# A change to a kernel

A Trainium2 kernel in raw Bass. Each change is traced through the code before it is run; then its result is given, and at the end why.

## The inputs

From the reference program:

~~~python
kernel_name = 'mk_gnn_resnorm_d1_gnn_r8_849a8b'
_drawn_inputs = setup_inputs
def setup_inputs(seed: int=0):
    np.random.seed(seed)
    _w = jnp.asarray
    def _rec_inputs():
        import jax
        import jax.numpy as jnp
        _gk = jax.random.key(seed)
        x = -0.0005121 + 1.001 * jax.random.normal(jax.random.fold_in(_gk, 1), (12500, 32), jnp.float32)
        src = jax.random.randint(jax.random.fold_in(_gk, 2), (400000,), 0, 12500, jnp.int32)
        dst = jax.random.randint(jax.random.fold_in(_gk, 3), (400000,), 0, 12500, jnp.int32)
        _o = jnp.argsort(dst, stable=True)
        src = src[_o]
        dst = dst[_o]
        edge_attr_32 = -9.77346e-05 + 0.999888 * jax.random.normal(jax.random.fold_in(_gk, 12), (400000, 32), jnp.float32)
        return (x, src, dst, edge_attr_32)
    x, src, dst, edge_attr_32 = _rec_inputs()
    def _L0_gnn_setup():
        import jax, jax.numpy as jnp
        import numpy as np
        N_NODES = 12500
        N_EDGES = 200000
        D = 32
        key = jax.random.key(seed)
        k1, k2, k3, k4, k5 = jax.random.split(key, 5)
        node_inputs = jax.random.normal(k1, (N_NODES, D), dtype=jnp.float32)
        edge_inputs = jax.random.normal(k2, (N_EDGES, D), dtype=jnp.float32)
        src = jax.random.randint(k3, (N_EDGES,), 0, N_NODES, dtype=jnp.int32)
        dst = jax.random.randint(k4, (N_EDGES,), 0, N_NODES, dtype=jnp.int32)
        lim = 1.0 / np.sqrt(D)
        W = jax.random.uniform(k5, (D, D), minval=-lim, maxval=lim, dtype=jnp.float32)
        b = jnp.zeros((D,), dtype=jnp.float32)
        eps = jnp.zeros((1,), dtype=jnp.float32)
        return {'node_inputs': node_inputs, 'edge_inputs': edge_inputs, 'src': src, 'dst': dst, 'W': W, 'b': b, 'eps': eps}
    _L0_gnn_all = _L0_gnn_setup()
    _L0_gnn_in = {k: v for k, v in _L0_gnn_all.items() if k in ('W', 'b', 'eps')}
    del _L0_gnn_all
    return {'x': x, 'src': src, 'dst': dst, 'edge_attr_32': edge_attr_32, 'L0_gnn_W': _L0_gnn_in['W'], 'L0_gnn_b': _L0_gnn_in['b'], 'L0_gnn_eps': _L0_gnn_in['eps']}
def setup_inputs(seed=0):
    import zlib
    import numpy as np
    out = dict(_drawn_inputs(seed))
    spreads = {'L0_gnn_b': (0.0, 0.708)}
    factors = {}
    for name, (base, spread) in spreads.items():
        noise = np.random.default_rng([zlib.crc32(name.encode()), seed]).standard_normal(out[name].shape)
        drawn = base * np.exp(spread * noise) if base else spread * noise
        out[name] = jnp.asarray(drawn.astype(out[name].dtype))
    for name, factor in factors.items():
        out[name] = (out[name] * factor).astype(out[name].dtype)
    return out
~~~

## The kernel

This version passes the check below. Parts that the changes do not touch are left out, as marked.

~~~python
import concourse.bass as bass
from concourse import mybir
from collections import namedtuple
from contextlib import ExitStack
Step = namedtuple("Step", "s u inside turns")
P = 128
PARTS = 3
def gnn_kernel(nc, x, src, dst, edge, weight, bias, eps, out):
    F32, I32, BF16 = mybir.dt.float32, mybir.dt.int32, mybir.dt.bfloat16
    F16, U16 = mybir.dt.float16, mybir.dt.uint16
    ALU, ACT, AX = mybir.AluOpType, mybir.ActivationFunctionType, mybir.AxisListType
    NODES, D = x.shape
    EDGES = src.shape[0]
    LOOK = 7
    POOLED = 7
    TILES = LOOK + POOLED
    SHORT = EDGES // P % TILES
    BATCH, FIRST = P * TILES, P * SHORT
    ROWS = (EDGES - FIRST) // BATCH
    BATCHES = ROWS + 1
    RING = 4
    ROW = TILES * D
    EVEN = 32
    BUCKETS = EVEN
    SUBS = NODES // (P * EVEN)
    SPLIT = SUBS * P * EVEN
    REST = NODES - SPLIT
    KEPT = -(-REST // EVEN)
    HALF = P // 2
    CAP = HALF - KEPT
    SLOTS = BUCKETS * CAP
    COLS = P * LOOK
    SIDE = P // D
    GROUPS = EVEN // 2
    KEYS = GROUPS // SIDE
    BLOCKS = (SUBS + 1) * EVEN
    FOUND = SIDE * D
    FOUND_BANK = 512 // FOUND
    RUN = 2 * CAP
    DVE_SUBS = SUBS - 1
    DVE_KEYS = KEYS - 2
    WINDOW = 40
    WINDOWS = -(-NODES // WINDOW)
    PAD = NODES + WINDOW
    FOUND_PARTS = PARTS * D
    SUMS = P - D
    SPANS = 2
    CLEARS = 4
    EARLY = 16
    HEAD, FROM, TO = 4, -3, ROWS + 3
    ROUNDS = (ROWS - 3 - HEAD) // RING
    TAIL = HEAD + ROUNDS * RING
    NP = 125
    NT = NODES // NP
    TGROUP = 4
    OGROUP = 4
    ROUNDS_OUT = [(0, NT // SIDE % OGROUP)] + [(t, OGROUP) for t in range(NT % (OGROUP * SIDE), NT, OGROUP * SIDE)]
    LN_EPS = 1e-5
    ZRING = 4
    assert SHORT <= POOLED and WINDOW <= P
    assert EDGES == FIRST + BATCH * ROWS and SHORT > 0 and PAD % CLEARS == 0 and ROUNDS > 0
    assert 0 < REST % EVEN and REST < P * 2 and D == EVEN and SLOTS % RUN == 0 and RUN <= P
    assert NODES == NP * NT and NT % TGROUP == 0 and NT % SIDE == 0 and NT // SIDE % OGROUP > 0 and SPANS * D <= SUMS
    def spans(values):
        batches = values[FIRST:].rearrange("(b e) -> b e", e=BATCH)
        return (batches[:, 0:P * POOLED].rearrange("b (p j) -> b p j", j=POOLED),
                batches[:, P * POOLED:BATCH].rearrange("b (p j) -> b p j", j=LOOK))
# ... lines 68 to 75 left out
    edge_first = edge[0:FIRST, :].rearrange("(p j) f -> p (j f)", j=SHORT)
    x_v = x.rearrange("(p t) f -> p t f", t=NT)
    x_even = x[0:SPLIT, :].rearrange("(j k b) f -> k j (b f)", k=P, b=EVEN)
    out_v = out.rearrange("(p t) f -> p t f", t=NT)
    slot_dram = nc.dram_tensor("slot_dram", [RING, SLOTS], F16, kind="Internal").ap()
    key_dram = nc.dram_tensor("key_dram", [RING, COLS], F16, kind="Internal").ap()
    ctx = ExitStack()
    with ctx:
        def sb(name, shape, dt=F32):
            return ctx.enter_context(nc.sbuf_tensor(name, shape, dt))
        def ps(name, cols=512):
            return ctx.enter_context(nc.psum_tensor(name, [P, cols], F32))
        def sem(name):
            return ctx.enter_context(nc.semaphore(name))
        index = [sb(f"index{s}", [P, POOLED], I32) for s in range(RING)]
        rows_all = sb("rows_all", [P, RING * POOLED * D])
        msg = [sb(f"msg{s}", [P, max(ROW, OGROUP * NP)]) for s in range(RING)]
# ... lines 93 to 96 left out
        oh2 = sb("oh2", [P, KEYS, COLS], BF16)
        slots = sb("slots", [P, 2, SLOTS], F16)
        keys = sb("keys", [P, RING, COLS], F16)
        table = sb("table", [P, PARTS, GROUPS, D], BF16)
# ... lines 101 to 103 left out
        side = sb("side", [P, ROWS, LOOK], F16)
        ob = sb("ob", [P, LOOK, BUCKETS], F16)
        counts = sb("counts", [P, LOOK, BUCKETS], F16)
        rank = sb("rank", [P, LOOK], F16)
        rank_max = sb("rank_max", [P, LOOK], F16)
        key = sb("key", [P, 2, LOOK], F16)
        in_slot = sb("in_slot", [P, LOOK, CAP], F16)
        placed = sb("placed", [P, LOOK, BUCKETS], F16)
        slot_row = sb("slot_row", [BUCKETS, 2, CAP], F16)
        mask = sb("mask", [P, 2, LOOK, SIDE], F16)
        picked = sb("picked", [P, LOOK, D])
        rel = sb("rel", [P, BATCHES, TILES], F16)
        base_f = sb("base_f", [1, BATCHES + ROWS])
        iota = sb("iota", [P, P], F16)
        lane_blocks = sb("lane_blocks", [P, KEYS, P], F16)
        kept_rows = sb("kept_rows", [P, HALF], BF16)
        x_sb = sb("x_sb", [NP, NT, D])
# ... lines 121 to 123 left out
        before = sb("before", [P, P], F16)
# ... lines 125 to 150 left out
        found = ps("found", 2 * 512)
        ranks = ps("ranks")
        win = ps("win")
        oh1 = oh1_store[:, 0:SUBS * SLOTS].rearrange("p (j c) -> p j c", j=SUBS)
        x_stage = oh1_store[:, :].bitcast(F32).rearrange("p (c f) -> p c f", f=D)
        kept_stage = slots[0:KEPT, :, :].rearrange("p s c -> p (s c)").bitcast(F32)[:, 0:EVEN * D].rearrange("p (b f) -> p b f", f=D)
        y_sb = x_sb
        src_sb = oh2[:, :, :].rearrange("p b c -> p (b c)").bitcast(I32)[:, 0:ROWS * LOOK].rearrange("p (b t) -> p b t", t=LOOK)
        keys_i = keys[:, :, :].rearrange("p s c -> p (s c)").bitcast(I32)
        iota_i = keys_i[:, 0:P]
        lanes_i = keys_i[:, P:P + KEYS]
        bits = keys_i[:, P + KEYS:P + KEYS + ROWS * LOOK]
        xT = [found[:, 0:512], found[:, 512:1024]]
        zT = l1
        z = [found[:, 0:512], found[:, 512:1024], ranks, win]
        zT_sb = msg
        sq_v = oh1_store[:, :].bitcast(F32)
        rows = [rows_all[:, s * POOLED * D:(s + 1) * POOLED * D] for s in range(RING)]
        far_rows = rows_all[:, 0:ROW]
        rank_ps = ranks[:, 0:LOOK * BUCKETS].rearrange("p (t b) -> p t b", b=BUCKETS)
        slot_ps = ranks[0:BUCKETS, 384:384 + CAP]
        rank_iota = ranks[:, 448:448 + CAP]
        win_iota = win[:, 512 - WINDOW:512]
        index_loaded = [sem(f"index_loaded{s}") for s in range(RING)]
        edges_loaded = [sem(f"edges_loaded{s}") for s in range(RING)]
        rows_gathered = [sem(f"rows_gathered{s}") for s in range(RING)]
        gathers_started = sem("gathers_started")
        sums_ready = sem("sums_ready")
        relu_ready = sem("relu_ready")
        onehot_ready = sem("onehot_ready")
        win_ready = sem("win_ready")
# ... lines 182 to 199 left out
        keys_squared = sem("keys_squared")
        oh2_act_ready = sem("oh2_act_ready")
        l1_ready = sem("l1_ready")
        table_ready = sem("table_ready")
        oh2_ready = sem("oh2_ready")
        blocks_looked = sem("blocks_looked")
        mask_ready = sem("mask_ready")
        picked_ready = sem("picked_ready")
        early_loaded = sem("early_loaded")
        src_loaded = sem("src_loaded")
        sources_described = sem("sources_described")
        dst_loaded = sem("dst_loaded")
        x_loaded = sem("x_loaded")
        zeros_ready = sem("zeros_ready")
# ... lines 214 to 252 left out
        def steps(eng, step, body=RING):
            def at(s, inside, turns):
                step(Step(s=s, u=(s if isinstance(s, int) else inside - 1) % RING, inside=inside > 0, turns=turns))
            for s in range(FROM, HEAD):
                at(s, 0, s // RING)
            with eng.Fori(0, ROUNDS * RING // body) as i:
                for u in range(body):
                    at(i * body + (HEAD + u), 1 + u, i + HEAD // body)
            for s in range(TAIL, TO):
                at(s, 0, s // RING)
        def has(st, ahead, count):
            return st.inside or 0 <= st.s + ahead < count
        def slot_of(st, ahead, n):
            return (st.u + ahead) % n
        def uses(st, ahead):
            return st.turns + (st.u + ahead) // RING
        def pair_uses(st, ahead):
            return st.turns * 2 + (st.u + ahead) // 2
        def tiles_of(m):
            return SHORT if isinstance(m, int) and m == 0 else TILES
        def row_of(m):
            return (m - 1) % BATCHES if isinstance(m, int) else m - 1
        def wait_count(eng, semaphore, count):
            if not (isinstance(count, int) and count <= 0):
                eng.wait_ge(semaphore, count)
        def messages(slot, n):
            return msg[slot][:, 0:n * D].rearrange("p (j f) -> p j f", f=D)
        def spans_of(n):
            return [range(0, min(n, POOLED)), range(POOLED, n)][:1 if n <= POOLED else SPANS]
        def gathered(slot, use):
            return use * (16 * POOLED) + (16 * SHORT if slot == 0 else 16 * POOLED)
        def edges_in(slot, use):
            return use * (16 * SPANS) + (16 if slot == 0 else 16 * SPANS)
        def of_row(store, row):
            return store[:, bass.ds(row, 1), :].rearrange("p o t -> p (o t)")
        def each(values, tiles, n):
            return values.rearrange("p (t o) -> p t o", o=1).to_broadcast([P, tiles, n])
        def count_up(store, tiles, n):
            return store[:, 0:n].rearrange("p (o c) -> p o c", o=1).to_broadcast([P, tiles, n])
        def lanes_of(b, times, n):
            return lane_blocks[:, b:b + 1, 0:n].to_broadcast([P, times, n])
        def win_sums(g):
            return win[g * D:(g + 1) * D, 0:WINDOW]
        def l1_of(g):
            k = g % SIDE
            return l1[g // SIDE][:, k * FOUND_PARTS:(k + 1) * FOUND_PARTS]
        aggX_v = aggX[:, 0:NODES].rearrange("f (p t) -> f t p", t=NT)
        def xT_group(g):
            return xT[g % 2][0:D, 0:TGROUP * NP].rearrange("f (t p) -> f t p", p=NP)
        def z_round(v, per):
            return v.rearrange("p (i r f) -> p i r f", i=per, f=D)
        def z_of(k):
            return z[k % ZRING][0:NP, 0:ROUNDS_OUT[k][1] * P]
        def sq_of(k):
            return sq_v[0:NP, (k % ZRING) * 512:(k % ZRING) * 512 + ROUNDS_OUT[k][1] * P]
        def one(ap3, b):
            return ap3[bass.ds(b, 1), :, :].rearrange("o p f -> (o p) f")
        @block.sync
        def _(sp):
# ... lines 312 to 320 left out
            sp.dma_start(src_sb[:, EARLY:ROWS, :], src_looked_p[:, EARLY:ROWS, :]).then_inc(src_loaded, 16)
            sp.dma_start(dst_sb[:, 0:ROWS, 0:POOLED], dst_spans[0].rearrange("b p j -> p b j")).then_inc(dst_loaded, 16)
            sp.dma_start(dst_sb[:, 0:ROWS, POOLED:TILES], dst_spans[1].rearrange("b p j -> p b j")).then_inc(dst_loaded, 16)
            sp.dma_start(dst_sb[:, ROWS, 0:SHORT], dst_first).then_inc(dst_loaded, 16)
            def load_index(st):
                if has(st, 4, BATCHES) and not (isinstance(st.s, int) and st.s + 4 < RING):
                    slot, use = slot_of(st, 4, RING), uses(st, 4)
                    sp.wait_ge(rows_gathered[slot], gathered(slot, use - 1))
                    sp.dma_start(index[slot][:, :], one(src_pooled, st.s + 3)).then_inc(index_loaded[slot], 16)
            def load_edges(st):
                if has(st, 3, BATCHES):
                    b, slot = st.s + 3, slot_of(st, 3, RING)
                    if not (isinstance(b, int) and b < RING):
                        sp.wait_ge(relu_ready, b - RING + 1)
                    if isinstance(b, int) and b == 0:
                        sp.dma_start(msg[0][:, 0:SHORT * D], edge_first).then_inc(edges_loaded[0], 16)
                    else:
                        sp.dma_start(msg[slot][:, 0:POOLED * D], one(edge_spans[0], b - 1)).then_inc(edges_loaded[slot], 16)
                        sp.dma_start(msg[slot][:, POOLED * D:ROW], one(edge_spans[1], b - 1)).then_inc(edges_loaded[slot], 16)
            def spread_keys(st):
                if has(st, 2, ROWS):
                    r, two, four = st.s + 2, slot_of(st, 2, 2), slot_of(st, 2, RING)
                    sp.wait_ge(key_ready, r + 1)
                    sp.dma_start(key_dram[four].rearrange("(p t) -> p t", t=LOOK), key[:, two, :]).then_inc(key_written, 16)
            def spread_slots(st):
                if has(st, 2, ROWS):
                    r, two, four = st.s + 2, slot_of(st, 2, 2), slot_of(st, 2, RING)
                    sp.wait_ge(slots_copied, r + 1)
                    sp.dma_start(slot_dram[four].rearrange("(b c) -> b c", c=CAP), slot_row[:, two, :]).then_inc(slots_written, 16)
                    sp.wait_ge(key_written, (r + 1) * 16)
                    sp.dma_start(keys[:, four, :], key_dram[four:four + 1, :].to_broadcast([P, COLS])).then_inc(keys_loaded[four], 16)
                    sp.wait_ge(slots_written, (r + 1) * 16)
                    if isinstance(r, int) and r == 0:
                        sp.wait_ge(xparts_ready, 1)
                    sp.dma_start(slots[:, two, :], slot_dram[four:four + 1, :].to_broadcast([P, SLOTS])).then_inc(slots_loaded[two], 16)
            def step(st):
                spread_keys(st)
                load_edges(st)
                spread_slots(st)
                load_index(st)
# ... lines 361 to 363 left out
            with sp.If(reach >= 1):
                sp.wait_ge(far_added, 1)
                sp.dma_start(far_index[:, 0:SHORT], src_first).then_inc(far_loaded, 16)
                sp.dma_start(far_dst[:, 0:SHORT], dst_first).then_inc(far_loaded, 16)
                sp.dma_start(msg[0][:, 0:SHORT * D], edge_first).then_inc(far_loaded, 16)
                with sp.Fori(0, ROWS) as row:
                    sp.wait_ge(far_added, row * WINDOWS + (WINDOWS + 1))
                    sp.dma_start(far_index[:, 0:POOLED], one(src_pooled, row)).then_inc(far_loaded, 16)
                    sp.dma_start(far_index[:, POOLED:TILES], one(src_looked, row)).then_inc(far_loaded, 16)
                    sp.dma_start(far_dst[:, 0:POOLED], one(dst_spans[0], row)).then_inc(far_loaded, 16)
                    sp.dma_start(far_dst[:, POOLED:TILES], one(dst_spans[1], row)).then_inc(far_loaded, 16)
                    sp.dma_start(msg[0][:, 0:POOLED * D], one(edge_spans[0], row)).then_inc(far_loaded, 16)
                    sp.dma_start(msg[0][:, POOLED * D:ROW], one(edge_spans[1], row)).then_inc(far_loaded, 16)
            for k, (t0, per) in enumerate(ROUNDS_OUT):
                t = slice(t0, t0 + per * SIDE)
# ... lines 379 to 385 left out
            def gather_tile(to, indices, j, done):
                pool.indirect_dma_start(to, None, x, bass.IndirectOffsetOnAxis(indices[:, j:j + 1], 0)).then_inc(done, 16)
            def gather(st):
                if has(st, 3, BATCHES):
                    b, slot, use = st.s + 3, slot_of(st, 3, RING), uses(st, 3)
                    if not (isinstance(b, int) and b < RING):
                        pool.wait_ge(sums_ready, b - RING + 1)
                    pool.wait_ge(index_loaded[slot], use * 16 + 16)
                    pool.sem_inc(gathers_started, 1)
                    for j in range(SHORT if isinstance(b, int) and b == 0 else POOLED):
                        gather_tile(rows[slot][:, j * D:(j + 1) * D], index[slot], j, rows_gathered[slot])
# ... lines 397 to 409 left out
        def _(dve):
            own_steps = [0]
            def own(ins):
                own_steps[0] += 1
                ins.then_inc(setup_step, 1)
                dve.wait_ge(setup_step, own_steps[0])
# ... lines 416 to 421 left out
            nc.vector.memset(rank_max[:, :].bitcast(U16), 0)
            nc.vector.memset(rel[:, ROWS, :].bitcast(U16), 0).then_inc(ones_ready, 1)
            dve.wait_ge(iota_ready, 2)
            nc.vector.tensor_copy(iota[:, :], iota_i)
            nc.vector.tensor_copy(rank_iota, iota_i[:, 0:CAP])
            nc.vector.tensor_copy(win_iota, iota_i[:, 0:WINDOW])
            own(nc.vector.tensor_copy(lanes[:, :], lanes_i))
            nc.vector.tensor_copy(lane_blocks[:, :, :], lanes[:, :].rearrange("p (b o) -> p b o", o=1).to_broadcast([P, KEYS, P]))
            nc.vector.tensor_scalar(minus_lanes[:, :], lanes[:, :], -1.0, None, ALU.mult)
            nc.vector.tensor_scalar(kept_rows[:, :], iota_i[:, 0:HALF], lanes[:, 0:1], float(CAP), ALU.subtract, ALU.is_equal)
            nc.vector.tensor_scalar(before[:, :], iota_i, lanes[:, 0:1], None, ALU.is_gt)
            nc.vector.tensor_scalar(ident[:, :], iota_i, lanes[:, 0:1], None, ALU.is_equal).then_inc(ident_ready, 1)
            dve.wait_ge(ident_ready, 1)
            def describe(some):
                n, count = src_sb[:, some, :], (some.stop - some.start) * LOOK
                t = bits[:, 0:count].rearrange("p (b t) -> p b t", t=LOOK)
# ... lines 438 to 490 left out
            def mark_buckets(st):
                if has(st, 3, ROWS):
                    r = st.s + 3
                    wait_count(dve, products_ready, r)
                    nc.vector.tensor_tensor(ob[:, :, :], count_up(rank_iota, LOOK, BUCKETS), each(of_row(bucket, r), LOOK, BUCKETS),
                                            ALU.is_equal).then_inc(ob_ready, 1)
            def count_before(st):
                if has(st, 2, ROWS):
                    r = st.s + 2
                    dve.wait_ge(ob_ready, r + 1)
                    dve.wait_ge(ranks_ready, r + 1)
                    nc.vector.tensor_tensor(counts[:, :, :], ob[:, :, :], rank_ps, ALU.mult).then_inc(counts_ready, 1)
            def find_rank(st):
                if has(st, 2, ROWS):
                    r = st.s + 2
                    dve.wait_ge(counts_ready, r + 1)
                    with nc.allow_low_precision(reason="whole numbers up to 1024"):
                        nc.vector.tensor_reduce(rank[:, :], counts[:, :, :], AX.X, ALU.add).then_inc(rank_ready, 1)
            def place_sources(st):
                if has(st, 2, ROWS):
                    r = st.s + 2
                    wait_count(dve, slots_ready, r)
                    nc.vector.tensor_tensor(placed[:, :, :], ob[:, :, :], each(of_row(place, r), LOOK, BUCKETS), ALU.mult).then_inc(products_ready, 1)
            def give_key(st):
                if has(st, 2, ROWS):
                    r = st.s + 2
                    wait_count(dve, key_written, (r - 1) * 16)
                    dve.wait_ge(rank_ready, r + 1)
                    nc.vector.tensor_tensor(key[:, slot_of(st, 2, 2), :], rank[:, :], of_row(key_base, r), ALU.add).then_inc(key_ready, 1)
            def give_slots(st):
                if has(st, 2, ROWS):
                    nc.vector.tensor_tensor(in_slot[:, :, :], count_up(rank_iota, LOOK, CAP), each(rank[:, :], LOOK, CAP), ALU.is_equal).then_inc(placed_ready, 1)
            def top_rank(st):
                if has(st, 1, ROWS):
                    nc.vector.tensor_tensor(rank_max[:, :], rank_max[:, :], rank[:, :], ALU.max).then_inc(top_ready, 1)
            def mark_slots(st, j):
                if has(st, 1, ROWS):
                    r, two = st.s + 1, slot_of(st, 1, 2)
                    if j == 0:
                        dve.wait_ge(slots_loaded[two], pair_uses(st, 1) * 16 + 16)
                        wait_count(dve, l1_ready, r * KEYS)
                    done = nc.vector.tensor_tensor(oh1[:, j, :].rearrange("p (b c) -> p b c", c=RUN), slots[:, two, :].rearrange("p (b c) -> p b c", c=RUN),
                                                   lanes_of(j, SLOTS // RUN, RUN), ALU.is_equal)
                    if j == DVE_SUBS - 1:
                        done.then_inc(oh1_ready, 1)
            def mark_keys(st, b):
                if has(st, 0, ROWS):
                    r, four = st.s, slot_of(st, 0, RING)
                    if b == 0:
                        if isinstance(r, int) and r == 0:
                            dve.wait_ge(sources_described, 1)
                        dve.wait_ge(keys_loaded[four], uses(st, 0) * 16 + 16)
                    wait_count(dve, blocks_looked, (r - 1) * KEYS + (b + 1))
                    nc.vector.tensor_tensor(oh2[:, b, :].rearrange("p (o c) -> p o c", c=P), keys[:, four, :].rearrange("p (o c) -> p o c", c=P),
                                            lanes_of(b, LOOK, P), ALU.is_equal).then_inc(oh2_ready, 1)
            def mark_sides(st, k):
                if k == 0 and has(st, -1, ROWS):
                    dve.wait_ge(sums_ready, st.s)
                    dve.wait_ge(mask_ready, st.s * 2)
                    dve.wait_ge(blocks_looked, st.s * KEYS)
                if has(st, 0, ROWS):
                    r, two = st.s, slot_of(st, 0, 2)
                    some = (slice(0, LOOK // 2), slice(LOOK // 2, LOOK))[k]
                    n = some.stop - some.start
                    nc.vector.tensor_tensor(mask[:, two, some, :], count_up(iota, n, SIDE), each(of_row(side, r)[:, some], n, SIDE),
                                            ALU.is_equal).then_inc(mask_ready, 1)
            def pick(st, k):
                if has(st, -1, ROWS):
                    two = slot_of(st, -1, 2)
                    nc.vector.copy_predicated(picked[:, :, :], mask[:, two, :, k:k + 1].bitcast(U16).to_broadcast([P, LOOK, D]),
                                              found[:, 0:LOOK * FOUND].rearrange("p (t s f) -> p t s f", t=LOOK, s=SIDE)[:, :, k, :]).then_inc(picked_ready, 1)
            def after_pick(st, k):
                if has(st, -1, ROWS):
                    dve.wait_ge(picked_ready, (st.s - 1) * SIDE + (k + 1))
            def add_rows(st):
                if has(st, 0, BATCHES):
                    m, slot, use = st.s, slot_of(st, 0, RING), uses(st, 0)
                    first = isinstance(m, int) and m == 0
                    dve.wait_ge(rows_gathered[slot], gathered(slot, use))
                    dve.wait_ge(edges_loaded[slot], edges_in(slot, use))
                    got = slice(0, (SHORT if first else POOLED) * D)
                    done = nc.vector.tensor_tensor(msg[slot][:, got], rows[slot][:, got], msg[slot][:, got], ALU.add)
                    if first:
                        done.then_inc(sums_ready, 1)
            def add_looked(st):
                if has(st, -1, ROWS):
                    slot = slot_of(st, 0, RING)
                    looked = slice(POOLED * D, ROW)
                    after_pick(st, SIDE - 1)
                    nc.vector.tensor_tensor(msg[slot][:, looked], picked[:, :, :].rearrange("p t f -> p (t f)"),
                                            msg[slot][:, looked], ALU.add).then_inc(sums_ready, 1)
            def mark(which, n):
                return nc.vector.tensor_tensor(onehots[:, 0:n, :], count_up(win_iota, n, WINDOW), each(which, n, WINDOW), ALU.is_equal)
            def mark_batch(st):
                if has(st, 0, BATCHES):
                    m = st.s
                    n = tiles_of(m)
                    wait_count(dve, win_ready, m)
                    mark(of_row(rel, row_of(m))[:, 0:n], n).then_inc(onehot_ready, 1)
            def add_window(st, g):
                if has(st, -2, BATCHES):
# ... lines 592 to 601 left out
                    at = aggX[g * D:(g + 1) * D, bass.ds(base, WINDOW)]
                    nc.vector.tensor_tensor(at, at, win_sums(g), ALU.add).then_inc(win_added[g], 1)
            def step(st):
                add_window(st, 0)
                add_window(st, 1)
                for b in range(DVE_KEYS):
                    mark_keys(st, b)
                add_rows(st)
                mark_sides(st, 0)
                pick(st, 0)
                after_pick(st, 0)
                top_rank(st)
                pick(st, 1)
                after_pick(st, 1)
                mark_sides(st, 1)
                pick(st, 2)
                after_pick(st, 2)
                count_before(st)
                pick(st, 3)
                find_rank(st)
                add_looked(st)
                place_sources(st)
                give_key(st)
                mark_buckets(st)
                give_slots(st)
                for j in range(DVE_SUBS):
                    mark_slots(st, j)
                mark_batch(st)
                if not st.inside:
                    if st.s == FROM:
                        dve.wait_ge(src_loaded, 16)
                        describe(slice(EARLY, ROWS))
                        dve.sem_inc(sources_described, 1)
                        split_x()
                    if st.s == FROM + 1:
                        prepare_weights()
                        place_edges()
# ... lines 639 to 643 left out
            own(nc.vector.scalar_tensor_tensor(bad[:, :], rel_max[:, :], float(WINDOW), bad[:, :], ALU.is_ge, ALU.add))
            nc.vector.scalar_tensor_tensor(bad[:, :], rel_min[:, :], 0.0, bad[:, :], ALU.is_lt, ALU.add).then_inc(bad_ready, 1)
            dve.wait_ge(bad_summed, 1)
            nc.vector.tensor_copy(far_flag[:, :], ranks[0:1, 0:1]).then_inc(flag_ready, 1)
# ... lines 648 to 697 left out
            def clear_sums(k):
                if k == 0:
                    act.wait_ge(zeros_ready, 1)
                n = PAD // CLEARS
                nc.scalar.copy(aggX[0:SUMS, k * n:(k + 1) * n], zeros[0:SUMS, :].to_broadcast([SUMS, n])).then_inc(aggX_cleared, 1)
            def fill_table(st, k):
                if has(st, 0, ROWS):
                    r = st.s
                    act.wait_ge(l1_ready, r * KEYS + (k + 1))
                    wait_count(act, blocks_looked, (r - 1) * KEYS + (k + 1))
                    nc.scalar.copy(table[:, :, k * SIDE:(k + 1) * SIDE, :].rearrange("p n g f -> p g n f"),
                                   l1[k][:, 0:SIDE * FOUND_PARTS].rearrange("p (g n f) -> p g n f", g=SIDE, f=D)).then_inc(table_ready, 1)
            def copy_slots(st):
                if has(st, 2, ROWS):
                    r, two = st.s + 2, slot_of(st, 2, 2)
                    wait_count(act, slots_written, (r - 1) * 16)
                    act.wait_ge(slots_ready, r + 1)
                    nc.scalar.copy(slot_row[:, two, :], slot_ps).then_inc(slots_copied, 1)
            def relu(st):
                if has(st, 0, BATCHES):
                    m, slot = st.s, slot_of(st, 0, RING)
                    n = tiles_of(m)
                    act.wait_ge(sums_ready, m + 1)
                    wait_count(act, win_ready, m)
                    nc.scalar.activation(relus[:, 0:n, :], messages(slot, n), ACT.Relu).then_inc(relu_ready, 1)
            def square_slots(st):
                if has(st, 1, ROWS):
                    r, two = st.s + 1, slot_of(st, 1, 2)
                    act.wait_ge(slots_loaded[two], pair_uses(st, 1) * 16 + 16)
                    wait_count(act, l1_ready, r * KEYS)
                    if isinstance(r, int) and r == 0:
                        act.wait_ge(xparts_ready, 1)
                    nc.scalar.activation(oh1[:, DVE_SUBS, :], slots[:, two, :], ACT.Square,
                                         bias=minus_lanes[:, DVE_SUBS:DVE_SUBS + 1]).then_inc(slots_squared, 1)
            def mark_slots(st):
                if has(st, 1, ROWS):
                    act.wait_ge(slots_squared, st.s + 2)
                    at = oh1[:, DVE_SUBS, :]
                    nc.scalar.activation(at, at, ACT.Relu, scale=-2.0, bias=1.0).then_inc(oh1_act_ready, 1)
            def square_keys(st, b):
                if has(st, 0, ROWS):
                    r, four = st.s, slot_of(st, 0, RING)
                    if b == DVE_KEYS:
                        if isinstance(r, int) and r == 0:
                            act.wait_ge(sources_described, 1)
                        act.wait_ge(keys_loaded[four], uses(st, 0) * 16 + 16)
                    wait_count(act, blocks_looked, (r - 1) * KEYS + (b + 1))
                    nc.scalar.activation(oh2[:, b, :], keys[:, four, :], ACT.Square, bias=minus_lanes[:, b:b + 1]).then_inc(keys_squared, 1)
            def mark_keys(st, b):
                if has(st, 0, ROWS):
                    act.wait_ge(keys_squared, st.s * (KEYS - DVE_KEYS) + (b - DVE_KEYS + 1))
                    at = oh2[:, b, :]
                    nc.scalar.activation(at, at, ACT.Relu, scale=-2.0, bias=1.0).then_inc(oh2_act_ready, 1)
            def step(st):
                for b in range(DVE_KEYS, KEYS):
                    square_keys(st, b)
                for b in range(DVE_KEYS, KEYS):
                    mark_keys(st, b)
                for k in range(KEYS):
                    fill_table(st, k)
                relu(st)
                copy_slots(st)
                square_slots(st)
                mark_slots(st)
                if not st.inside and FROM <= st.s < FROM + CLEARS:
                    clear_sums(st.s - FROM)
# ... lines 764 to 768 left out
                def relu_far(b, n):
                    act.wait_ge(far_sums, b + 1)
                    nc.scalar.activation(relus[:, 0:n, :], messages(0, n), ACT.Relu).then_inc(far_relu, 1)
# ... lines 772 to 793 left out
        def _(pe):
# ... lines 795 to 804 left out
            def prepare_weights():
                pe.wait_ge(weights_loaded, 16 * (P // D))
                nc.tensor.matmul(win[:, 0:D], w_rep[:, :], ident[0:D, 0:D], start=True, stop=True).then_inc(w_ready, 1)
                pe.wait_ge(bias_ready, 1)
                nc.tensor.matmul(win[:, D:D + 1], bias_row[:, :, :].rearrange("o r f -> o (r f)"), one_row[:, 0:1], start=True, stop=True).then_inc(w_ready, 1)
                pe.wait_ge(bases_ready, 1)
                pe.wait_ge(wb_ready, 1)
                nc.tensor.matmul(win[:, 0:BATCHES + ROWS], one_row[:, :], base_f[:, :], start=True, stop=True).then_inc(bases_spread, 1)
            def place_kept():
                pe.wait_ge(xparts_ready, 1)
                for b in range(EVEN):
                    g, half = b // (2 * SIDE) * SIDE + b % SIDE, b // SIDE % 2
                    nc.tensor.matmul(l1_of(g)[half * HALF:(half + 1) * HALF, :], kept_rows[0:KEPT, :],
                                     xparts[0:KEPT, SUBS * EVEN + b, :, :].rearrange("p n f -> p (n f)"), start=True, stop=True)
            def look_in_buckets(st):
                if has(st, 0, ROWS):
                    r = st.s
                    pe.wait_ge(oh1_ready, r + 1)
                    pe.wait_ge(oh1_act_ready, (r + 1) * (SUBS - DVE_SUBS))
                    for g in range(GROUPS):
                        if g % SIDE == 0:
                            wait_count(pe, table_ready, (r - 1) * KEYS + g // SIDE + 1)
                        for j in range(SUBS):
                            for half in range(2):
                                b = g // SIDE * 2 * SIDE + half * SIDE + g % SIDE
                                last = nc.tensor.matmul(
                                    l1_of(g)[half * HALF:half * HALF + CAP, :], oh1[:, j, b * CAP:(b + 1) * CAP],
                                    xparts[:, j * EVEN + b, :, :].rearrange("p n f -> p (n f)"),
                                    start=(j == 0), stop=(j == SUBS - 1))
                        if g % SIDE == SIDE - 1:
                            last.then_inc(l1_ready, 1)
            def look_in_table(st, b):
                if has(st, 0, ROWS):
                    r = st.s
                    if b == 0:
                        wait_count(pe, picked_ready, r * SIDE)
                    if b < DVE_KEYS:
                        pe.wait_ge(oh2_ready, r * DVE_KEYS + (b + 1))
                    else:
                        pe.wait_ge(oh2_act_ready, r * (KEYS - DVE_KEYS) + (b - DVE_KEYS + 1))
                    pe.wait_ge(table_ready, r * KEYS + (b + 1))
                    marks = oh2[:, b, :].rearrange("p (e t) -> p t e", t=LOOK)
                    for t in range(LOOK):
                        for n in range(PARTS):
                            last = nc.tensor.matmul(
                                found[:, t * FOUND:(t + 1) * FOUND], marks[:, t, :],
                                table[:, n, b * SIDE:(b + 1) * SIDE, :].rearrange("p g f -> p (g f)"),
                                start=(b == 0 and n == 0 and t % FOUND_BANK == 0), stop=(b == KEYS - 1 and n == PARTS - 1),
                                skip_group_check=True)
                    last.then_inc(blocks_looked, 1)
            def sum_tiles(n):
                for g, tiles in enumerate(spans_of(n)):
                    for j in tiles:
                        last = nc.tensor.matmul(win_sums(g), relus[:, j, :], onehots[:, j, :], start=(j == tiles.start), stop=(j == tiles.stop - 1))
                return last
            def sum_batch(st):
                if has(st, -1, BATCHES):
                    m = st.s - 1
                    if isinstance(m, int) and m == 0:
                        pe.wait_ge(wb_ready, 1)
                    wait_count(pe, win_added[0], m)
                    wait_count(pe, win_added[1], m - 1)
                    pe.wait_ge(onehot_ready, m + 1)
                    pe.wait_ge(relu_ready, m + 1)
                    sum_tiles(tiles_of(m)).then_inc(win_ready, 1)
            def count_ranks(st):
                if has(st, 3, ROWS):
                    r = st.s + 3
                    pe.wait_ge(ob_ready, r + 1)
                    wait_count(pe, counts_ready, r)
                    wait_count(pe, slots_copied, r)
                    nc.tensor.matmul(rank_ps, before[:, :], ob[:, :, :], start=True, stop=False)
                    for d in range(1, LOOK):
                        last = nc.tensor.matmul(rank_ps[:, d:LOOK, :], ones[:, :], ob[:, 0:LOOK - d, :], start=False, stop=(d == LOOK - 1))
                    last.then_inc(ranks_ready, 1)
            def fill_slots(st):
                if has(st, 2, ROWS):
                    r = st.s + 2
                    pe.wait_ge(placed_ready, r + 1)
                    wait_count(pe, slots_copied, r)
                    for t in range(LOOK):
                        last = nc.tensor.matmul(slot_ps, placed[:, t, :], in_slot[:, t, :], start=(t == 0), stop=(t == LOOK - 1))
                    last.then_inc(slots_ready, 1)
            def step(st):
                look_in_buckets(st)
                sum_batch(st)
                look_in_table(st, 0)
                fill_slots(st)
                look_in_table(st, 1)
                count_ranks(st)
                look_in_table(st, 2)
                look_in_table(st, 3)
                if not st.inside and st.s == FROM + 1:
                    prepare_weights()
                    place_kept()
            steps(pe, step, 1)
            pe.wait_ge(bad_ready, 1)
            nc.tensor.matmul(ranks[0:1, 0:1], bad[:, :], one_col[:, :], start=True, stop=True).then_inc(bad_summed, 1)
            pe.wait_ge(flag_ready, 1)
            reach = pe.value_load(far_flag[0:1, 0:1], min_val=0, max_val=P * 3)
            with pe.If(reach >= 1):
                def sum_far(b, n):
                    with pe.Fori(0, WINDOWS) as w:
                        pe.wait_ge(far_relu, b + 1)
                        pe.wait_ge(far_added, b * WINDOWS + w + 1)
                        pe.wait_ge(far_onehot, b * WINDOWS + w + 1)
                        sum_tiles(n).then_inc(far_win, 1)
# ... lines 912 to 932 left out
def kernel(x, src, dst, edge_attr_32, L0_gnn_W, L0_gnn_b, L0_gnn_eps):
# ... lines 934 to 940 left out
    args = [nc.dram_tensor(n, a.shape, mb.dt.from_np(a.dtype), kind="ExternalInput").ap() for n, a in arrays.items()]
    out = nc.dram_tensor("out", list(x.shape), mb.dt.float32, kind="ExternalOutput").ap()
# ... lines 943 to 946 left out
~~~

## The check

Each version is built for the chip and then run in the instruction-level simulator with its race detector on. The run must end, and the outputs must be finite and agree with the reference within bounds. A version can fail by a data race, a semaphore race, a deadlock, NaN or inf, wrong values, a read of memory that it has not written, or a refusal by the build. The simulator fills memory that was never written with NaN and refuses most reads of bytes that still belong to an earlier tile.

## Change 1, to the kernel above

~~~diff
--- before.py
+++ after.py
@@ -34,11 +34,10 @@
     GROUPS = EVEN // 2
     KEYS = GROUPS // SIDE
     BLOCKS = (SUBS + 1) * EVEN
-    FOUND = SIDE * D
-    FOUND_BANK = 512 // FOUND
+    HALVES = [(0, 512 // LOOK), (512 // LOOK, P)]
     RUN = 2 * CAP
     DVE_SUBS = SUBS - 1
-    DVE_KEYS = KEYS - 2
+    DVE_KEYS = KEYS - 1
     WINDOW = 40
     WINDOWS = -(-NODES // WINDOW)
     PAD = NODES + WINDOW
@@ -57,7 +56,8 @@
     ROUNDS_OUT = [(0, NT // SIDE % OGROUP)] + [(t, OGROUP) for t in range(NT % (OGROUP * SIDE), NT, OGROUP * SIDE)]
     LN_EPS = 1e-5
     ZRING = 4
-    assert SHORT <= POOLED and WINDOW <= P
+    assert SHORT <= POOLED and WINDOW <= P and SIDE * D == P and (P - 512 // LOOK) * LOOK <= 512
+    assert WINDOW * 2 + LOOK * D <= 512
     assert EDGES == FIRST + BATCH * ROWS and SHORT > 0 and PAD % CLEARS == 0 and ROUNDS > 0
     assert 0 < REST % EVEN and REST < P * 2 and D == EVEN and SLOTS % RUN == 0 and RUN <= P
     assert NODES == NP * NT and NT % TGROUP == 0 and NT % SIDE == 0 and NT // SIDE % OGROUP > 0 and SPANS * D <= SUMS
@@ -79,6 +79,7 @@
     out_v = out.rearrange("(p t) f -> p t f", t=NT)
     slot_dram = nc.dram_tensor("slot_dram", [RING, SLOTS], F16, kind="Internal").ap()
     key_dram = nc.dram_tensor("key_dram", [RING, COLS], F16, kind="Internal").ap()
+    side_dram = nc.dram_tensor("side_dram", [RING, COLS], F16, kind="Internal").ap()
     ctx = ExitStack()
     with ctx:
         def sb(name, shape, dt=F32):
@@ -110,8 +111,11 @@
         in_slot = sb("in_slot", [P, LOOK, CAP], F16)
         placed = sb("placed", [P, LOOK, BUCKETS], F16)
         slot_row = sb("slot_row", [BUCKETS, 2, CAP], F16)
-        mask = sb("mask", [P, 2, LOOK, SIDE], F16)
-        picked = sb("picked", [P, LOOK, D])
+        sides = sb("sides", [P, RING, COLS], F16)
+        masked = sb("masked", [P, LOOK, P])
+        lane_side = sb("lane_side", [P, 1])
+        lane_feature = sb("lane_feature", [P, 1])
+        fold = sb("fold", [P, D])
         rel = sb("rel", [P, BATCHES, TILES], F16)
         base_f = sb("base_f", [1, BATCHES + ROWS])
         iota = sb("iota", [P, P], F16)
@@ -159,7 +163,8 @@
         keys_i = keys[:, :, :].rearrange("p s c -> p (s c)").bitcast(I32)
         iota_i = keys_i[:, 0:P]
         lanes_i = keys_i[:, P:P + KEYS]
-        bits = keys_i[:, P + KEYS:P + KEYS + ROWS * LOOK]
+        lane_bits = keys_i[:, P + KEYS:P + KEYS + 2]
+        bits = keys_i[:, P + KEYS + 2:P + KEYS + 2 + ROWS * LOOK]
         xT = [found[:, 0:512], found[:, 512:1024]]
         zT = l1
         z = [found[:, 0:512], found[:, 512:1024], ranks, win]
@@ -171,6 +176,7 @@
         slot_ps = ranks[0:BUCKETS, 384:384 + CAP]
         rank_iota = ranks[:, 448:448 + CAP]
         win_iota = win[:, 512 - WINDOW:512]
+        back = win[:, WINDOW:WINDOW + LOOK * D]
         index_loaded = [sem(f"index_loaded{s}") for s in range(RING)]
         edges_loaded = [sem(f"edges_loaded{s}") for s in range(RING)]
         rows_gathered = [sem(f"rows_gathered{s}") for s in range(RING)]
@@ -203,8 +209,10 @@
         table_ready = sem("table_ready")
         oh2_ready = sem("oh2_ready")
         blocks_looked = sem("blocks_looked")
-        mask_ready = sem("mask_ready")
-        picked_ready = sem("picked_ready")
+        side_written = sem("side_written")
+        sides_loaded = [sem(f"sides_loaded{s}") for s in range(RING)]
+        masked_ready = sem("masked_ready")
+        back_ready = sem("back_ready")
         early_loaded = sem("early_loaded")
         src_loaded = sem("src_loaded")
         sources_described = sem("sources_described")
@@ -342,6 +350,9 @@
                     r, two, four = st.s + 2, slot_of(st, 2, 2), slot_of(st, 2, RING)
                     sp.wait_ge(key_ready, r + 1)
                     sp.dma_start(key_dram[four].rearrange("(p t) -> p t", t=LOOK), key[:, two, :]).then_inc(key_written, 16)
+                    if not (isinstance(r, int) and r < RING):
+                        sp.wait_ge(masked_ready, (r - RING + 1) * 2)
+                    sp.dma_start(side_dram[four].rearrange("(p t) -> p t", t=LOOK), of_row(side, r)).then_inc(side_written, 16)
             def spread_slots(st):
                 if has(st, 2, ROWS):
                     r, two, four = st.s + 2, slot_of(st, 2, 2), slot_of(st, 2, RING)
@@ -349,6 +360,8 @@
                     sp.dma_start(slot_dram[four].rearrange("(b c) -> b c", c=CAP), slot_row[:, two, :]).then_inc(slots_written, 16)
                     sp.wait_ge(key_written, (r + 1) * 16)
                     sp.dma_start(keys[:, four, :], key_dram[four:four + 1, :].to_broadcast([P, COLS])).then_inc(keys_loaded[four], 16)
+                    sp.wait_ge(side_written, (r + 1) * 16)
+                    sp.dma_start(sides[:, four, :], side_dram[four:four + 1, :].to_broadcast([P, COLS])).then_inc(sides_loaded[four], 16)
                     sp.wait_ge(slots_written, (r + 1) * 16)
                     if isinstance(r, int) and r == 0:
                         sp.wait_ge(xparts_ready, 1)
@@ -426,6 +439,11 @@
             nc.vector.tensor_copy(rank_iota, iota_i[:, 0:CAP])
             nc.vector.tensor_copy(win_iota, iota_i[:, 0:WINDOW])
             own(nc.vector.tensor_copy(lanes[:, :], lanes_i))
+            nc.vector.tensor_scalar(lane_bits[:, 0:1], lanes_i[:, 0:1], D.bit_length() - 1, None, ALU.logical_shift_right)
+            own(nc.vector.tensor_scalar(lane_bits[:, 1:2], lanes_i[:, 0:1], D - 1, None, ALU.bitwise_and))
+            nc.vector.tensor_copy(lane_side[:, :], lane_bits[:, 0:1])
+            own(nc.vector.tensor_copy(lane_feature[:, :], lane_bits[:, 1:2]))
+            nc.vector.tensor_scalar(fold[:, :], iota_i[:, 0:D], lane_feature[:, 0:1], None, ALU.is_equal)
             nc.vector.tensor_copy(lane_blocks[:, :, :], lanes[:, :].rearrange("p (b o) -> p b o", o=1).to_broadcast([P, KEYS, P]))
             nc.vector.tensor_scalar(minus_lanes[:, :], lanes[:, :], -1.0, None, ALU.mult)
             nc.vector.tensor_scalar(kept_rows[:, :], iota_i[:, 0:HALF], lanes[:, 0:1], float(CAP), ALU.subtract, ALU.is_equal)
@@ -543,25 +561,18 @@
                     wait_count(dve, blocks_looked, (r - 1) * KEYS + (b + 1))
                     nc.vector.tensor_tensor(oh2[:, b, :].rearrange("p (o c) -> p o c", c=P), keys[:, four, :].rearrange("p (o c) -> p o c", c=P),
                                             lanes_of(b, LOOK, P), ALU.is_equal).then_inc(oh2_ready, 1)
-            def mark_sides(st, k):
-                if k == 0 and has(st, -1, ROWS):
-                    dve.wait_ge(sums_ready, st.s)
-                    dve.wait_ge(mask_ready, st.s * 2)
-                    dve.wait_ge(blocks_looked, st.s * KEYS)
-                if has(st, 0, ROWS):
-                    r, two = st.s, slot_of(st, 0, 2)
-                    some = (slice(0, LOOK // 2), slice(LOOK // 2, LOOK))[k]
-                    n = some.stop - some.start
-                    nc.vector.tensor_tensor(mask[:, two, some, :], count_up(iota, n, SIDE), each(of_row(side, r)[:, some], n, SIDE),
-                                            ALU.is_equal).then_inc(mask_ready, 1)
-            def pick(st, k):
+            def mask_found(st, h):
                 if has(st, -1, ROWS):
-                    two = slot_of(st, -1, 2)
-                    nc.vector.copy_predicated(picked[:, :, :], mask[:, two, :, k:k + 1].bitcast(U16).to_broadcast([P, LOOK, D]),
-                                              found[:, 0:LOOK * FOUND].rearrange("p (t s f) -> p t s f", t=LOOK, s=SIDE)[:, :, k, :]).then_inc(picked_ready, 1)
-            def after_pick(st, k):
-                if has(st, -1, ROWS):
-                    dve.wait_ge(picked_ready, (st.s - 1) * SIDE + (k + 1))
+                    r, four = st.s - 1, slot_of(st, -1, RING)
+                    if h == 0:
+                        dve.wait_ge(sides_loaded[four], uses(st, -1) * 16 + 16)
+                        wait_count(dve, back_ready, r)
+                        dve.wait_ge(blocks_looked, (r + 1) * KEYS)
+                    e0, e1 = HALVES[h]
+                    nc.vector.scalar_tensor_tensor(masked[:, :, e0:e1].rearrange("p t e -> p e t"),
+                                                   sides[:, four, e0 * LOOK:e1 * LOOK].rearrange("p (e t) -> p e t", t=LOOK), lane_side[:, 0:1],
+                                                   found[:, h * 512:h * 512 + (e1 - e0) * LOOK].rearrange("p (e t) -> p e t", t=LOOK),
+                                                   ALU.is_equal, ALU.mult).then_inc(masked_ready, 1)
             def add_rows(st):
                 if has(st, 0, BATCHES):
                     m, slot, use = st.s, slot_of(st, 0, RING), uses(st, 0)
@@ -576,9 +587,8 @@
                 if has(st, -1, ROWS):
                     slot = slot_of(st, 0, RING)
                     looked = slice(POOLED * D, ROW)
-                    after_pick(st, SIDE - 1)
-                    nc.vector.tensor_tensor(msg[slot][:, looked], picked[:, :, :].rearrange("p t f -> p (t f)"),
-                                            msg[slot][:, looked], ALU.add).then_inc(sums_ready, 1)
+                    dve.wait_ge(back_ready, st.s)
+                    nc.vector.tensor_tensor(msg[slot][:, looked], back, msg[slot][:, looked], ALU.add).then_inc(sums_ready, 1)
             def mark(which, n):
                 return nc.vector.tensor_tensor(onehots[:, 0:n, :], count_up(win_iota, n, WINDOW), each(which, n, WINDOW), ALU.is_equal)
             def mark_batch(st):
@@ -607,21 +617,14 @@
                 for b in range(DVE_KEYS):
                     mark_keys(st, b)
                 add_rows(st)
-                mark_sides(st, 0)
-                pick(st, 0)
-                after_pick(st, 0)
+                mask_found(st, 0)
+                mask_found(st, 1)
                 top_rank(st)
-                pick(st, 1)
-                after_pick(st, 1)
-                mark_sides(st, 1)
-                pick(st, 2)
-                after_pick(st, 2)
                 count_before(st)
-                pick(st, 3)
                 find_rank(st)
-                add_looked(st)
                 place_sources(st)
                 give_key(st)
+                add_looked(st)
                 mark_buckets(st)
                 give_slots(st)
                 for j in range(DVE_SUBS):
@@ -837,21 +840,26 @@
                 if has(st, 0, ROWS):
                     r = st.s
                     if b == 0:
-                        wait_count(pe, picked_ready, r * SIDE)
+                        wait_count(pe, masked_ready, r * 2)
                     if b < DVE_KEYS:
                         pe.wait_ge(oh2_ready, r * DVE_KEYS + (b + 1))
                     else:
                         pe.wait_ge(oh2_act_ready, r * (KEYS - DVE_KEYS) + (b - DVE_KEYS + 1))
                     pe.wait_ge(table_ready, r * KEYS + (b + 1))
-                    marks = oh2[:, b, :].rearrange("p (e t) -> p t e", t=LOOK)
+                    for n in range(PARTS):
+                        for h, (e0, e1) in enumerate(HALVES):
+                            last = nc.tensor.matmul(
+                                found[:, h * 512:h * 512 + (e1 - e0) * LOOK], table[:, n, b * SIDE:(b + 1) * SIDE, :].rearrange("p g f -> p (g f)"),
+                                oh2[:, b, e0 * LOOK:e1 * LOOK], start=(b == 0 and n == 0), stop=(b == KEYS - 1 and n == PARTS - 1))
+                    last.then_inc(blocks_looked, 1)
+            def send_back(st):
+                if has(st, -1, ROWS):
+                    r = st.s - 1
+                    pe.wait_ge(sums_ready, r + 1)
+                    pe.wait_ge(masked_ready, (r + 1) * 2)
                     for t in range(LOOK):
-                        for n in range(PARTS):
-                            last = nc.tensor.matmul(
-                                found[:, t * FOUND:(t + 1) * FOUND], marks[:, t, :],
-                                table[:, n, b * SIDE:(b + 1) * SIDE, :].rearrange("p g f -> p (g f)"),
-                                start=(b == 0 and n == 0 and t % FOUND_BANK == 0), stop=(b == KEYS - 1 and n == PARTS - 1),
-                                skip_group_check=True)
-                    last.then_inc(blocks_looked, 1)
+                        last = nc.tensor.matmul(back[:, t * D:(t + 1) * D], masked[:, t, :], fold[:, :], start=True, stop=True)
+                    last.then_inc(back_ready, 1)
             def sum_tiles(n):
                 for g, tiles in enumerate(spans_of(n)):
                     for j in tiles:
@@ -887,6 +895,7 @@
                     last.then_inc(slots_ready, 1)
             def step(st):
                 look_in_buckets(st)
+                send_back(st)
                 sum_batch(st)
                 look_in_table(st, 0)
                 fill_slots(st)
~~~

### Trace

1. The diff, hunk by hunk.
- Constants: `FOUND`, `FOUND_BANK` go; `HALVES` comes; `DVE_KEYS` goes from 2 to 3; two asserts.
- DRAM: `side_dram` [4, 896] F16.
- SBUF: `mask`, `picked` go; `sides`, `masked`, `lane_side`, `lane_feature`, `fold` come.
- `lane_bits` is cut from the `keys` store; `bits` moves by 2.
- PSUM: `back` is columns 40 to 263 of bank `win`.
- Semaphores: `mask_ready`, `picked_ready` go; `side_written`, `sides_loaded[4]`, `masked_ready`, `back_ready` come.
- SP: two more DMAs per row.
- DVE set-up: five instructions.
- DVE: `mark_sides`, `pick`, `after_pick` become `mask_found`; `add_looked` reads `back` and moves behind `give_key`.
- PE: `look_in_table` turned round; `send_back` new, in front of `sum_batch`.

2. Numbers. SHORT = 3125 % 14 = 3, ROWS = 223, BATCHES = 224, COLS = 896, KEYS = 4, CAP = 57. `HALVES` is (0,73), (73,128): 511 and 385 columns, each within a 512-column bank. `back` takes 224 columns: 40 + 224 = 264, below `win_iota` at 472. The asserts hold (80 + 224 = 304).

3. Are the turned matmuls right? The stationary is `table[:, n, 4b:4b+4, :]`, [128, 128]; the moving operand is `oh2[:, b, ...]`, columns e*7+t as `key_dram` lays them with "(p t)". The result is `found[(g f), e*7+t]` in the first half; the second half starts at column 512 with e = 73. `start=(b == 0 and n == 0)` occurs once per half, and the halves lie in two banks, so no group clears the other's bits. Dropping `skip_group_check` leaves one open group per bank. Closed.

4. Is the selection right? `lane_side` is p >> 5 and `lane_feature` is p & 31, since `lanes[:, 0:1]` serves as the partition number in `before`. `mask_found` forms (sides == lane_side) * found, with one PSUM input, and the product with `fold` adds the four groups into feature f. `back[e, t*32+f]` matches the layout that `picked` had. Values closed. `masked` and `fold` are both F32, and the output of 32 columns per matmul stays in one bank.

5. Set-up. `bits` ends at 134 + 1561 = 1695 of 1792 words. `lane_bits` is read after `own(...)` waits for the second shift. `fold` reads `lane_feature` after another `own`. The first DMA into `keys` waits `key_written`, hence `key_ready`, after these on DVE. `fold` reaches PE through `masked_ready`. Closed.

6. Is the `sides` ring safe? Row r uses slot r % 4. `sp.wait_ge(masked_ready, (r - RING + 1) * 2)` for r = 4 wants 2, i.e. row 0 masked, so its load into `sides[:, 0]` is over. The read waits `sides_loaded[four]`: s = 1 gives slot 0, use 0, count 16; s = 4 gives slot 3 and use 1 + (-1)//4 = 0, count 16; s = 223 is row 222. `side_written` is waited for in the same SP step, so only one such DMA is in flight. `describe` is partly left out, so the writes of `side` cannot be seen; `key_ready` of row r comes after DVE's work on that row's description.

7. `DVE_KEYS` = 3: ACT makes block 3 alone; `keys_squared` is waited for at s*1 + 1, and `oh2_act_ready` at r*1 + 1. Counts agree.

8. Deadlock? DVE step s: `mask_found` waits `blocks_looked` 4s (PE step s-1), then `add_looked` waits `back_ready` s. PE step s: `look_in_buckets` needs `oh1_ready` s+1, given by DVE step s-1; then `send_back` needs `masked_ready` 2s, given earlier in DVE step s. `place_sources` needs fill_slots of PE step s-1. No cycle.

9. `send_back` against DVE's use of bank `win`. Its matmuls write all four quadrants. DVE's `mark_batch(s-1)` and both `add_window` calls of step s precede `mask_found(s)`, which gives the 2s that `send_back` waits for. The previous `add_looked` is covered by `pe.wait_ge(sums_ready, r + 1)`. Closed for `send_back` itself.

10. What follows `send_back` on PE? `sum_batch(st)` with m = s-1 writes `win[0:32, 0:40]` and, for m > 0, `win[32:64, 0:40]`. Meanwhile `add_looked(s)`, released by `back_ready` s, reads `win[:, 40:264]` on partitions 0 to 127. Same bank, quadrants 0 and 1. Is there an order between them?

11. The waits of `sum_batch` at step s:
- `win_added[0]` >= s-1 and `win_added[1]` >= s-2: windows added up to batch s-2.
- `onehot_ready` >= s: `mark_batch(s-1)`, DVE step s-1.
- `relu_ready` >= s: `relu(m = s-1)`, which waits `sums_ready` >= s. `add_rows` of batch 0 gives 1, and `add_looked` at step s' makes it s'+1. So s is reached at DVE step s-1.

None needs `add_looked(s)`, which makes it s+1. In the other direction `add_looked(s)` waits only `back_ready` s, incremented by the last matmul of `send_back`, ahead of `sum_batch`. The `win_ready` >= s wait stands in `mark_batch(s)`, after `add_looked` on DVE.

12. First trip, s = 1: `send_back` raises `back_ready` to 1; PE goes on to `sum_batch(0)`, whose needs (`onehot_ready` 1, `relu_ready` 1) come from step 0; DVE may read `back` at the same time. Middle trip, s = 100: `sum_batch(99)` needs `sums_ready` 100 through ACT, already reached at DVE step 99, while `add_looked(100)` reads. Last, s = 223: `sum_batch(222)` against `add_looked(223)`. The gap recurs every step, with 14 matmuls in most.

13. Are disjoint columns a defence? The Trainium skill's PSUM page says a TensorE write and a VectorE read in one bank and 32-partition quadrant at the same time collide even at different addresses, and wants the guard by bank and quadrant. Columns 0 to 39 and 40 to 263 are one bank, so the separation does not help.

14. Can timing hide it? After `mask_found`, DVE has `top_rank`, `count_before`, `find_rank`, `place_sources`, `give_key` before `add_looked`; PE has seven matmuls of `send_back` and then `sum_batch`, whose inputs are long ready. Those spans are comparable, so overlap over 223 rows is plausible, and no semaphore excludes it.

15. Other PSUM accesses. `found`: `look_in_table(0)` waits `masked_ready` 2r, and `mask_found` waits `blocks_looked`; ordered. `ranks`: `fill_slots` waits `placed_ready`, and `count_ranks` waits `slots_copied`; untouched by the diff. SBUF grows by about 10 KiB per partition; the whole total cannot be formed from the printed lines.

16. Weighing: arithmetic, layouts, ring counts and progress close. The one fault is DVE's read of `back` in bank `win` beside PE's `sum_batch` writes to quadrants 0 and 1, unordered from s = 1 on. The forecast is a PSUM bank conflict reported as a race; a space refusal is the lesser alternative.

Verdict before the run: it fails with a data race (chance of passing: 13 in 100).

### Result

The version failed with a data race.

~~~text
PsumBankConflict: PSUM bank conflict (core 0): DVE READ(win) and the earlier PE WRITE(win) both use PSUM bank 7, partitions 0-31, and nothing orders them: the earlier instruction is PE instruction #410 and engine DVE is only synchronized with PE instructions through #407.
Prior Instruction I-3143 :  PE Matmult out=[dt.float32@win_set:[[512, 32], [1, 40]]] in=[dt.float32@onehots_set+80:[[560, 128], [1, 40]], dt.float32@relus_set+64:[[448, 128], [1, 32]]] start_tensor_calc=False stop_tensor_calc=True tile_size=(128, 32) tile_position=(0, 0)  update:S[win_ready]++1
Current Instruction I-1038 : DVE TensorTensor wait:S[back_ready]>=1 out=[dt.float32@msg1_set+224:[[500, 128], [1, 224]]] in=[dt.float32@win_set+40:[[512, 128], [1, 224]], dt.float32@msg1_set+224:[[500, 128], [1, 224]]] op=AluOpType.add  update:S[sums_ready]++1
~~~

## Trying a fix

Steps 10 to 12 found it at s = 1: DVE I-1038 is `add_looked`, released by `back_ready` 1 (PE #407), while PE #410 is the last matmul of `sum_batch(0)`, in bank 7. A repair must put `back_ready` behind `sum_batch`; swapping two calls needs no new wait.

~~~diff
--- before.py
+++ after.py
@@ -896,6 +896,6 @@
             def step(st):
                 look_in_buckets(st)
+                sum_batch(st)
                 send_back(st)
-                sum_batch(st)
                 look_in_table(st, 0)
                 fill_slots(st)
~~~

`back_ready` s now follows `sum_batch(s-1)` on PE, so `add_looked(s)` reads after those writes. The next `sum_batch` waits `onehot_ready` s+1, from `mark_batch(s)` behind `add_looked(s)`. `sum_batch(s-1)` needs only DVE step s-1 and the `add_window` calls that open step s, so no cycle arises. At s = 224 `send_back` is absent. What remains is a second fault in left-out lines or in the values, which looks unlikely. Chance of passing: 87 in 100.

The patched version passed the check.

The pass confirms that no race is reported with `sum_batch` ahead; the version was not run on a chip. The swap cures the fault. "A repair must" is too strong: a guarded wait for `sums_ready` s+1 in `sum_batch` would order the pair too. "needs only DVE step s-1" omits PE's wait on `relu_ready`, which ACT raises.

## Why change 1 failed

The deciding rule, from the Trainium skill's PSUM page, is one bank and quadrant, not one address: a TensorE write and a VectorE read there need an order between them. By that page a chip is harmed when the two overlap: an error and wrong read data. Before the change `add_looked` read `picked` in SBUF, so this read of the bank did not exist.

The trace in hindsight. Steps 10 and 11 decided it; step 12 named the first trip, s = 1, which the message shows. The message says nothing of its middle and last trips.

Step 5 has a false word: "waits for the second shift"; the instruction inside `own` is `ALU.bitwise_and`, and only the one before it shifts. Its conclusion stands.

Step 14's "Those spans are comparable" is a guess with no times behind it; the message needs only the missing order. Step 6 rested on the left-out `describe`, and step 9 in part on the left-out lines of `add_window`.

The pass of the patched version settles the doubt on space in step 15: it differs from the failing one only in the order of two calls, so the same buffers fit. It likewise shows that the layouts of steps 3 and 4 give values within the bounds.

To carry over. When a new PSUM region is put in a bank that is already in use, look for an order between each access to it and every access of another engine to the same bank and quadrant, whatever the columns. Among these are the matmuls that stand after the one that raises the reader's semaphore.
